# A change to a kernel

A Trainium2 kernel in raw Bass. Each change is traced through the code before it is run; then its result is given, and at the end why.

## The inputs

The reference program's inputs, by name, type and shape:

~~~text
L0_attn_u: float32 [2, 512, 256]
L0_attn_in_proj_kernel: float32 [256, 1288]
L0_attn_conv1d_weight: float32 [768, 4]
L0_attn_conv1d_bias: float32 [768]
L0_attn_dt_bias: float32 [8]
L0_attn_A_log: float32 [8]
L0_attn_D: float32 [8]
L0_attn_norm_weight: float32 [512]
L0_attn_out_proj_kernel: float32 [512, 256]
L0_ffn_in_gamma: float32 [256]
L0_ffn_in_beta: float32 [256]
L0_ffn_agg_w: float32 [256, 256]
L0_ffn_agg_b: float32 [256]
L0_ffn_pn_gamma: float32 [256]
L0_ffn_pn_beta: float32 [256]
L0_ffn_d1_w: float32 [256, 1024]
L0_ffn_d1_b: float32 [1024]
L0_ffn_d2_w: float32 [1024, 256]
L0_ffn_d2_b: float32 [256]
L0_ffn_bc_w: float32 [256, 256]
L0_ffn_bc_b: float32 [256]
L0_ffn_gate_w: float32 [256, 256]
L0_ffn_gate_b: float32 [256]
L0_ffn_out_gamma: float32 [256]
L0_ffn_out_beta: float32 [256]
~~~

## The kernel

This version passes the check below. Parts that the changes do not touch are left out, as marked.

~~~python
from contextlib import ExitStack
import concourse.bass as bass
from concourse import mybir
F32 = mybir.dt.float32
BF16 = mybir.dt.bfloat16
F32R = mybir.dt.float32r
AX = mybir.AxisListType
ALU = mybir.AluOpType
ACT = mybir.ActivationFunctionType
P = 128
def macaron_program(nc: bass.Bass, a, out):
    NB, L, D = a["u"].shape
    KT = D // P
    NT = NB * L // P
    NC = L // P
    DI, CW = a["out_proj"].shape[0], a["conv_w"].shape[1]
    NH = a["D"].shape[0]
    HD = DI // NH
    CD = a["conv_w"].shape[0]
    CT = CD // P
    XT = DI // P
    H = a["d1_w"].shape[1]
    HT = H // P
    STEPS = 4
    PAIRS = NT // 2
    LAST = [NC * (b + 1) - 1 for b in range(NB)]
    ORDER = [3, 0, 7, 1, 2, 4, 5, 6]
    EPS_LN, EPS_FFN = 1e-5, 1e-6
    with ExitStack() as ctx:
        def sb(name, shape, dt=F32):
            return ctx.enter_context(nc.sbuf_tensor(name, shape, dt))
        def sem(name):
            return ctx.enter_context(nc.semaphore(name))
        banks = [ctx.enter_context(nc.psum_tensor(f"bank{i}", [P, 512], F32)) for i in (0, 1)]
        seg_ps = ctx.enter_context(nc.psum_tensor("seg_ps", [P, 1024], F32))
        banks += [seg_ps[:, 0:512], seg_ps[:, 512:1024]]
        banks += [ctx.enter_context(nc.psum_tensor(f"bank{i}", [P, 512], F32)) for i in (4, 5, 6, 7)]
        bank = [x[:, :] for x in banks]
        x_sb = [sb(f"x{n}", [P, NT, D]) for n in range(3)]
        x_sb.append(x_sb[0])
        xn = sb("xn", [P, NT, D])
        NI = a["in_proj"].shape[1]
        with ExitStack() as in_proj_only:
# ... lines 44 to 50 stand in the diff
        seg_stat = sb("seg_stat", [P, NT, P], F32R)
        E_more = sb("E_more", [P, 4, NH, P])
        beyond_w_in = sb("beyond_w_in", [P, 2 * KT * NI - NT * P - 4 * NH * P])
        ident = sb("ident", [P, P])
        ones = sb("ones", [P, P])
        avg = sb("avg", [P, P])
        tri = sb("tri", [P, P])
        below = sb("below", [P, P], BF16)
        quarter = sb("quarter", [P, 9])
        q_all, q_plus, q_high, q_hi = [quarter[:, n:n + 1] for n in range(5, 9)]
        head_of_row = sb("head_of_row", [P, NH])
        tile_of_row = sb("tile_of_row", [P, 4])
        row_tiles = sb("row_tiles", [P, 16])
        ones_r = sb("ones_r", [P, P], F32R)
        mhalf = sb("mhalf", [P, 1])
        w_out = sb("w_out", [P, XT, D])
        w_gate = sb("w_gate", [P, KT, D])
        w_agg = sb("w_agg", [P, KT, D])
        w_bc = sb("w_bc", [P, KT, D])
        w_d1 = sb("w_d1", [P, 3, KT, H], BF16)
        w_d2 = sb("w_d2", [P, 3, HT, D], BF16)
        conv_w = sb("conv_w", [P, CT, CW])
        gate_b_parts = sb("gate_b_parts", [P, D], F32R)
        gam = sb("gam", [P, D])
        bet = sb("bet", [P, D])
        head_par = sb("head_par", [P, 3, NH])
        ROWS = [[("in_gamma", KT), ("in_beta", KT), ("agg_b", KT), ("pn_gamma", KT), ("pn_beta", KT)],
                [("d2_b", KT), ("d1_b", HT), ("norm_w", XT), ("conv_b", CT)]]
        row_at, n_rows = {}, [0, 0]
        for g, group in enumerate(ROWS):
            for name, n in group:
                row_at[name] = (g, n_rows[g], n)
                n_rows[g] += n
        rows = [yd[0:n_rows[g], 0, g * P:(g + 1) * P] for g in range(2)]
        xl = yd[0:NB * KT, 0, 2 * P:3 * P]
        cols = [sb(f"cols{g}", [P, n_rows[g]]) for g in range(2)]
        def col(name):
            g, at, n = row_at[name]
            return cols[g][:, at:at + n]
        OTHERS = [i for i in range(NT) if i not in LAST]
        PAIR = [[2 * g, 2 * g + 1] for g in range(PAIRS)]
        LN = [("in", PAIR[g], EPS_LN) for g in range(PAIRS)]
        LN_ORDER = [("out", 0), ("out", 1), ("mamba", 0), ("mamba", 1), ("out", 2), ("out", 3), ("mamba", 2), ("mamba", 3),
            ("in2", 0), ("in2", 1), ("in2", 2), ("in2", 3), ("in2", 4), ("in2", 5), ("out2", 0), ("in2", 6),
            ("in2", 7), ("out2", 1), ("out2", 2), ("out2", 3)]
        OUT1, MAMBA, IN2, OUT2 = {}, {}, {}, {}
        for kind, g in LN_ORDER:
            {"out": OUT1, "mamba": MAMBA, "in2": IN2, "out2": OUT2}[kind][g] = len(LN)
            LN.append({"out": ("out", PAIR[g % PAIRS], EPS_FFN), "mamba": ("mamba", PAIR[g % PAIRS], EPS_LN), "in2": ("in", [ORDER[g]], EPS_LN),
                       "out2": ("out", ORDER[2 * (g % PAIRS):2 * (g % PAIRS) + 2], EPS_FFN)}[kind])
        LN_TILES = [g[1] for g in LN]
        LN_EPS = [g[2] for g in LN]
        bn_before = [sum(len(t) for t in LN_TILES[:k]) for k in range(len(LN_TILES) + 1)]
        bn = sb("bn", [P, bn_before[-1], 6])
        mv = sb("mv", [P, bn_before[-1], 2])
        ve = sb("ve", [P, bn_before[-1]])
        rstd = sb("rstd", [P, bn_before[-1]])
        nb = sb("nb", [P, NT])
        nb_in = sb("nb_in", [P, NT])
        last_ve = sb("last_ve", [P, NB])
        last_rstd = sb("last_rstd", [P, NB])
        xnn = sb("xnn", [P, NB, D])
        sz = sb("sz", [P, NT, DI])
        sg, o = sz[:, :, 0:D], sz[:, :, D:2 * D]
        xcol = sb("xcol", [P, KT, NB])
        xc_col = sb("xc_col", [P, KT, NB])
        xsq = sb("xsq", [P, KT, NB])
        xg = sb("xg", [P, KT, NB + 1])
        c0 = sb("c0", [P, KT])
        th = sb("th", [P, NB, KT, NB])
        T = sb("T", [P, KT, 7, NB])
        Hh = sb("Hh", [P, HT, 3, NB])
        d2b = sb("d2b", [P, KT, 3, NB])
        def high(t):
            return t.bitcast(BF16)[:, :, :, 1::2]
        T_high, H_high, d2b_high = high(T[:, :, :, :]), high(Hh[:, :, :, :]), high(d2b[:, :, :, :])
        ident_b = sb("ident_b", [P, P], BF16)
        centre = sb("centre", [P, 3, P], BF16)
        mu = sb("mu", [P, 2, NB])
        m2 = sb("m2", [P, NB])
        moments = sb("moments", [P, 2, NB])
        vs = sb("vs", [P, NB])
        rs = sb("rs", [P, NB])
        gW = sb("gW", [P, HT])
        c1 = sb("c1", [P, HT])
        c1_half = sb("c1_half", [P, HT])
        gWm = sb("gWm", [P, HT, NB])
        hc = sb("hc", [P, HT, NB])
        hs = sb("hs", [P, HT, NB])
        hb = sb("hb", [P, HT, NB])
        warm = sb("warm", [P, 1])
        bc_b_parts = sb("bc_b_parts", [P, D], F32R)
        cv = sb("cv", [P, 3, L])
        flat_cv = cv[:, :, :].rearrange("p t n -> p (t n)")
        uT = flat_cv[:, 0:2 * DI].rearrange("p (s t n) -> p s t n", s=2, n=P)
        usq = flat_cv[:, 2 * DI:3 * DI]
        xc = sb("xc", [P, CT, NB * L])
        flat_xc = xc[:, :, :].rearrange("p t n -> p (t n)")
        raw = [flat_xc[:, q * KT * H // 2:(q + 1) * KT * H // 2] for q in range(4)]
        xnT1 = flat_xc[:, 2 * KT * H:2 * KT * H + KT * NT * P].rearrange("p (t n) -> p t n", t=KT)
        AT_IN, AT_MEAN, AT_VAR, AT_DOWN, HW = 0, 8, 24, 32, 8
        def part(q, c):
            w = (w_d1, w_d2)[q // 2][:, c, :, :].rearrange("p t n -> p (t n)")
            n = KT * H // 2
            return w[:, q % 2 * n:(q % 2 + 1) * n]
        N64 = NT * NH
        dtv = sb("dtv", [P, NT, NH])
        dtn = sb("dtn", [P, NT, NH])
        dte = sb("dte", [P, NT, NH])
        dtl = sb("dtl", [P, NT, NH])
        dt = sb("dt", [P, NT, NH])
        ea = sb("ea", [P, NH])
        dA = sb("dA", [P, NT, NH])
        cs = sb("cs", [P, NT, NH])
        tot = dte
        ecs = sb("ecs", [P, NT, NH])
        dec = sb("dec", [P, NT, NH])
        rest, erest = dtn, dtl
        wd = sb("wd", [P, NT, NH])
        QT = NT // 2
        cs_hi = sb("cs_hi", [P, 2, P], F32R)
        cs_rows = sb("cs_rows", [P, 2, P])
        seg_mov = sb("seg_mov", [P, 2, NH, P], F32R)
        E_Sd = sb("E_Sd", [P, 2 * NH * P + 2 * DI])
        E_first = E_Sd[:, 0:2 * NH * P].rearrange("p (j h l) -> p j h l", j=2, h=NH)
        Sd = E_Sd[:, 2 * NH * P:].rearrange("p (j n) -> p j n", j=2)
        raw_in = E_Sd[:, 0:KT * NI].rearrange("p (t n) -> p t n", t=KT)
        E_BUFFERS = 6
        def E(p):
            j = p % E_BUFFERS
            return E_first[:, j, :, :] if j < 2 else E_more[:, j - 2, :, :]
        after = sb("after", [P, P])
        Bt = sb("Bt", [P, 2, P])
        cs4 = Bt
        rows_gate_b = Bt[0:2, :, :].rearrange("o a p -> o (a p)")
        rows_bc_b = yd[0:2, 1, 0:D]
        bc_b_low = yd[0:2, 1, D:2 * D]
        xt = sb("xt", [P, NT, DI])
        w_rest = [xt[:, 2 * q:2 * q + 2, :].rearrange("p t n -> p (t n)") for q in range(4)]
        xw = sb("xw", [P, 2, DI])
        XDT_ORDER = [0, 1, 2, 4, 3, 5, 6, 7]
        S_first = x_sb[0][:, :, :].rearrange("p t n -> p (t n)").rearrange("p (s n) -> p s n", n=DI)
        ss = sb("ss", [P, NT])
        se = sb("se", [P, NT])
        sr = sb("sr", [P, NT])
        ld_xl, ld_agg, ld_gate, ld_bc, ld_aff, ld_head, ld_in, ld_conv, ld_out = map(
            sem, "ld_xl ld_agg ld_gate ld_bc ld_aff ld_head ld_in ld_conv ld_out".split())
        ld_rows = [sem(f"ld_rows{g}") for g in range(2)]
        ld_x = [sem(f"ld_x{b}") for b in range(NB)]
        ld_d = [sem(n) for n in ("ld_d1_first", "ld_d1_second", "ld_d2_first", "ld_d2_second")]
        consts_zeroed, consts_done, gamma_ready, beta_ready, out_scaled = map(
            sem, "consts_zeroed consts_done gamma_ready beta_ready out_scaled".split())
        rows_T, cols_ready = map(sem, "rows_T cols_ready".split())
        bn_done, ag_done, ve_done, rstd_done, nb_done, nb_in_done, xn_first, xn_mamba, xn2_done, xnn_done = map(
            sem, "bn_done ag_done ve_done rstd_done nb_done nb_in_done xn_first xn_mamba xn2_done xnn_done".split())
        last_ve_done, last_rstd_done = map(sem, "last_ve_done last_rstd_done".split())
        xnT_ps, xnT_done, gate_ps, sg_done = map(sem, "xnT_ps xnT_done gate_ps sg_done".split())
        w_in_hi, w_in_lo, xnT_hi, xnT_lo = map(sem, "w_in_hi w_in_lo xnT_hi xnT_lo".split())
        xnT2_ps, xnT2_done, gate2_ps, sg2_done = map(sem, "xnT2_ps xnT2_done gate2_ps sg2_done".split())
        w_hi, w_left, w_mid, w_lo = map(sem, "w_hi w_left w_mid w_lo".split())
        centre_done, d2b_done, warm_done = map(sem, "centre_done d2b_done warm_done".split())
        xl_ps, xl_done, beta_in_done, xg_done = map(sem, "xl_ps xl_done beta_in_done xg_done".split())
# ... lines 213 to 240 left out
        def every_partition(v):
            return as_row(v).to_broadcast([P, v.shape[0]])
        def all_of(n):
            return 16 * n
        STATES = [i for i in range(NT) if i % NC < NC - 1]
        Z_ORDER = [3, 0, 7, 1, 2, 4, 5, 6]
        def state(i):
            n = STATES.index(i)
            return S_first[:, n, :] if n < NT // 2 else S_more[:, n - NT // 2, :]
# ... lines 250 to 268 left out
        def _(sp):
# ... lines 270 to 278 left out
            for h in range(2):
                rows_of = a["d2_w"][h * H // 2:(h + 1) * H // 2, :]
                sp.dma_start(raw[2 + h].rearrange("p (t n) -> p t n", n=D), rows_of.rearrange("(t p) n -> p t n", p=P)).then_inc(ld_d[2 + h], 16)
            for b in range(NB):
                sp.dma_start(x_sb[0][:, NC * b:NC * (b + 1), :], x_tiles[:, NC * b:NC * (b + 1), :]).then_inc(ld_x[b], 16)
            sp.dma_start(rows_gate_b, as_row(a["gate_b"]).to_broadcast([2, D])).then_inc(ld_gate, 16)
            sp.dma_start(gam[:, :], every_partition(a["out_gamma"])).then_inc(ld_aff, 16)
            sp.dma_start(bet[:, :], every_partition(a["out_beta"])).then_inc(ld_aff, 16)
            for n, name in enumerate(("dt_bias", "A_log", "D")):
# ... lines 288 to 290 left out
            sp.dma_start(rows_bc_b, as_row(a["bc_b"]).to_broadcast([2, D])).then_inc(ld_bc, 16)
            sp.dma_start(w_bc[:, :, :], a["bc_w"].rearrange("(t p) n -> p t n", p=P)).then_inc(ld_bc, 16)
            sp.dma_start(raw_in, a["in_proj"].rearrange("(t p) n -> p t n", p=P)).then_inc(ld_in, 16)
            sp.dma_start(w_out[:, :, :], a["out_proj"].rearrange("(t p) n -> p t n", p=P)).then_inc(ld_out, 16)
            for p, i in enumerate(ORDER):
                sp.wait_ge(x_done, NT + p + 1)
                sp.dma_start(out_tiles[:, i, :], x_sb[3][:, i, :]).then_inc(stored, 16)
            sp.wait_ge(stored, all_of(NT))
        @block.gpsimd
        def _(pool):
            for t, v in ((ident, 0.0), (ones, 1.0), (avg, 1.0 / D), (tri, 1.0), (after, 1.0), (mhalf, -0.5)):
# ... lines 302 to 304 left out
            pool.memset(T[:, :, 3, :], 1.0).then_inc(rows_zeroed, 1)
# ... lines 306 to 312 left out
            def inv_root(dst, src, n):
                return pool.tensor_tensor(dst, src, mhalf[:, 0:1].to_broadcast([P, n]), ALU.pow)
# ... lines 315 to 321 left out
            def add_beta(x, part):
                pool.wait_ge(beta_ready, 1)
                pool.tensor_tensor(x[:, part, :], x[:, part, :],
                                   bet[:, :].unsqueeze(1).to_broadcast([P, part.stop - part.start, D]), ALU.add).then_inc(xb_done, 1)
# ... lines 326 to 341 left out
            def seg_moving(g):
                pool.wait_ge(row_of, 8)
                pool.wait_ge(cs_rows_done, 5)
                pool.tensor_tensor(seg_mov[:, g, :, :], cs_rows[:, g, :].unsqueeze(1).to_broadcast([P, NH, P]),
                                   head_of_row[:, :].unsqueeze(2).to_broadcast([P, NH, P]), ALU.mult).then_inc(mov_done, 1)
            def seg_stationary(g):
                pool.wait_ge(z_ps, NT)
                pool.wait_ge(proj_ps, NB * CT)
                pool.wait_ge(cs_rows_done, 5)
                pool.tensor_tensor(seg_stat[:, QT * g:QT * (g + 1), :], cs_hi[:, g, :].bitcast(F32).unsqueeze(1).to_broadcast([P, QT, P]),
                                   tile_of_row[:, :].unsqueeze(2).to_broadcast([P, QT, P]), ALU.mult).then_inc(stat_done, 1)
            def per_head(dst, src, w):
                return pool.tensor_tensor(dst.rearrange("p (h q) -> p h q", h=NH), src.rearrange("p (h q) -> p h q", h=NH),
                                          w.unsqueeze(2).to_broadcast([P, NH, HD]), ALU.mult)
            def x_scaled(i):
                pool.wait_ge(xt_done, i + 1)
                pool.tensor_tensor(by_channel_head(x_by_D(i)), xt[:, i, :].rearrange("p (t a q) -> p t a q", t=XT, q=HD),
                                   head_par[:, 2, :].rearrange("p (t a) -> p t a", t=XT).unsqueeze(3).to_broadcast([P, XT, NH // XT, HD]),
# ... lines 360 to 383 left out
            def add_xn2(p):
                i = ORDER[p]
                pool.wait_ge(ob_done, NT + p + 1)
# ... lines 387 to 461 left out
        def _(act):
# ... lines 463 to 473 left out
            def gate(i):
                act.wait_ge(gate_ps, i + 1)
                act.activation(sg[:, i, :], bank[(2, 3, 6, 7)[i % 4]][:, 0:D], ACT.Tanh, scale=0.5).then_inc(sg_done, 1)
# ... lines 477 to 581 left out
            def evac_xnT2(p):
# ... lines 583 to 586 left out
                act.activation(xnT2[:, p % 2, :, :], bank[1][:, 0:D].rearrange("p (t n) -> p t n", t=KT), ACT.Copy)\
                   .then_inc(xnT2_done, 1)
            def gate2(p):
                act.wait_ge(gate2_ps, p + 1)
                act.activation(sg[:, ORDER[p], :], bank[2 + p % 2][:, 0:D], ACT.Tanh, scale=0.5).then_inc(sg2_done, 1)
# ... lines 592 to 705 left out
        def _(pe):
# ... lines 707 to 735 left out
            def gate(i):
# ... lines 737 to 743 left out
                dst = bank[(2, 3, 6, 7)[i % 4]][:, 0:D]
# ... lines 745 to 761 left out
                last.then_inc(xl_ps, 1)
            def thought_in():
                pe.wait_ge(xnn_done, NB)
                pe.wait_ge(Bt_done, len(STATES))
                for b in range(NB):
                    for t in range(KT):
                        last = pe.matmul(bank[5][:, AT_IN + t * NB + b:AT_IN + t * NB + b + 1], xnn[:, b, t * P:(t + 1) * P], ident[:, P - 1:P],
                                         start=True, stop=True)
                last.then_inc(last_ps, 1)
            def thought_agg(f):
                if f == 0:
                    pe.wait_ge(ld_agg, 16)
                    pe.wait_ge(beta_in_done, 1)
                pe.wait_ge(xg_done, f + 1)
                if f == 1:
                    pe.wait_ge(conv_done, (CW - 1) * NB * CT)
                width = NB + 1 if f == 0 else NB
                for m in range(KT):
                    at = m * (NB + 1)
                    for t in range(KT):
                        last = pe.matmul(bank[4][:, at:at + width], w_agg[:, t, m * P:(m + 1) * P], xg[:, t, 0:width],
                                         start=(t == 0), stop=(t == KT - 1))
                last.then_inc(agg_ps, 1)
            def first_mean(f):
                pe.wait_ge(th0_done, NB + f)
                for t in range(KT):
                    last = average(AT_MEAN, t, th[:, f, t, :])
                last.then_inc(mean0_ps, 1)
            def bias_of_hidden(t):
                pe.wait_ge(ld_d[t], 16)
                pe.wait_ge(cols_ready, 1)
                for m in range(HT):
                    last = pe.matmul(bank[6][:, t * HT + m:t * HT + m + 1], raw[t][:, m * P:(m + 1) * P], col("pn_beta")[:, t:t + 1],
                                     start=True, stop=True)
                last.then_inc(c1_ps, 1)
            def means(f, s):
                n = STEPS * f + s
                pe.wait_ge(sq_lo, n + 1)
                if n == 0:
                    pe.wait_ge(centre_done, 4)
                    pe.wait_ge(rows_zeroed, 3)
                for t in range(KT):
                    last = pe.matmul(bank[5][:, AT_MEAN:AT_MEAN + 7 * NB], centre[:, 2, :], T_high[:, t, :, :], start=(t == 0), stop=(t == KT - 1))
                last.then_inc(mean_ps, 1)
            def up(f, s):
                n = STEPS * f + s
                if n == 0:
                    pe.wait_ge(w_lo, 2 * KT)
                    pe.wait_ge(d2b_done, 3)
                    pe.wait_ge(c0_done, 1)
                width = 4 if n == 0 else 3
                for m in range(HT):
                    for c in range(3):
                        for t in range(KT):
                            last = pe.matmul(bank[4][:, m * HW:m * HW + width * NB], w_d1[:, c, t, m * P:(m + 1) * P], T_high[:, t, 0:width, :],
                                             start=(c == 0 and t == 0), stop=(c == 2 and t == KT - 1))
                last.then_inc(h_ps, 1)
            def carried(f, s):
                pe.wait_ge(moments_done, STEPS * f + s + 1)
                both = bank[5][:, AT_DOWN:AT_DOWN + KT * 3 * NB]
                pe.matmul(both, ident_b[:, :], d2b_high[:, :, :, :], start=True, stop=False)
                for m in range(KT):
                    for t in range(KT):
                        pe.matmul(both[:, m * 3 * NB:(m + 1) * 3 * NB], centre[:, 0 if t == m else 1, :], T_high[:, t, 0:3, :], start=False, stop=False)
            def down(f, s):
                n = STEPS * f + s
                pe.wait_ge(h_lo, n + 1)
                if n == 0:
                    pe.wait_ge(w_lo, 8)
                for m in range(KT):
                    for c in range(3):
                        for t in range(HT):
                            last = pe.matmul(bank[5][:, AT_DOWN + m * 3 * NB:AT_DOWN + (m + 1) * 3 * NB], w_d2[:, c, t, m * P:(m + 1) * P],
                                             H_high[:, t, :, :], start=False, stop=(m == KT - 1 and c == 2 and t == HT - 1))
                last.then_inc(d2_ps, 1)
            def spread_bias(f):
                pe.wait_ge(ld_bc, all_of(2))
                pe.wait_ge(bc_b_done, 3)
                pe.matmul(bank[4], ones_r[:, :], bc_b_parts[:, :].unsqueeze(1).to_broadcast([P, NB, D]), start=True, stop=False)
            def spread(f):
# ... lines 842 to 848 stand in the diff
            bias_of_hidden(0)
            thought_agg(0)
            turn_rows(1)
            first_mean(0)
            for s in range(STEPS):
                means(0, s)
                up(0, s)
                carried(0, s)
                if s == 0:
                    bias_of_hidden(1)
                if s == 2:
                    turn(0, 0)
                if s == 3:
                    turn(0, 1)
                down(0, s)
            def idle_products(n):
                for _ in range(n):
                    pe.matmul(bank[5], ident_b[:, :], w_d1[:, 0, 0, 0:512], start=True, stop=True)
            def dt_products(tiles):
                base = DI + CD
                pe.wait_ge(w_in_lo, KT)
                for i in tiles:
                    pe.wait_ge(xnT_lo, i // 2 + 1)
                    tok = slice(i * P, (i + 1) * P)
                    dst = bank[5][:, i * 2 * NH:(i + 1) * 2 * NH]
                    for t in range(KT):
                        pe.matmul(dst, xnT[:, 0, t, tok], w_in[:, :, t, base:base + NH], start=(t == 0), stop=False)
                        last = pe.matmul(dst[:, 0:NH], xnT[:, 1, t, tok], w_in[:, 0, t, base:base + NH], start=False, stop=(t == KT - 1))
                    last.then_inc(dt_ps, 1)
            PARTS = ((0, 0), (0, 1), (1, 0))
            def project(n):
                b, ct = divmod(n, CT)
                if n < 2:
                    pe.wait_ge(sg_done, 5 + n)
                elif n == 2:
                    pe.wait_ge(ob_done, NT)
                else:
                    pe.wait_ge(conv_done, (CW - 1) * (n - 2))
                pe.wait_ge(w_in_lo, KT)
                pe.wait_ge(xnT_lo, (b + 1) * NC // 2)
                for t in range(KT):
                    for w, x in PARTS:
                        last = pe.matmul(bank[(2, 3, 4)[n % 3]], w_in[:, w, t, DI + ct * P:DI + (ct + 1) * P], xnT[:, x, t, b * L:(b + 1) * L],
                                         start=(t == 0 and w + x == 0), stop=(t == KT - 1 and w == 1))
                last.then_inc(proj_ps, 1)
            def gate_z(n):
                after_last_reader(6 + n % 2, "z", n)
                if n < 2:
                    pe.wait_ge(sg_done, 7 + n)
                pe.wait_ge(w_in_lo, KT)
                i = Z_ORDER[n]
                pe.wait_ge(xnT_lo, i // 2 + 1)
                for t in range(KT):
                    for x, w in PARTS:
                        last = pe.matmul(bank[6 + n % 2], xnT[:, x, t, i * P:(i + 1) * P], w_in[:, w, t, 0:DI],
                                         start=(t == 0 and w + x == 0), stop=(t == KT - 1 and x == 1))
                last.then_inc(z_ps, 1)
            def sums():
                pe.wait_ge(dA_done, 1)
                moving = dA[:, :, :].rearrange("p t h -> p (t h)")
                pe.matmul(bank[5][:, 0:N64], tri[:, :], moving, start=True, stop=True)
                pe.matmul(bank[5][:, N64:2 * N64], ones[:, :], moving, start=True, stop=True).then_inc(cs_ps, 1)
            def turn_x(i):
                pe.wait_ge(xc_done, CT * (i // NC) + XT)
                after_last_reader(i % 2, "x", i)
                for t in range(XT):
                    last = pe.transpose(bank[i % 2][:, t * P:(t + 1) * P], xc[:, t, i * P:(i + 1) * P], ident[:, :])
                last.then_inc(xt_ps, 1)
            def turn_B(n):
                i = STATES[n]
                pe.wait_ge(xc_done, CT * (i // NC) + XT + 1)
                if n > 0:
                    pe.wait_ge(Bt_done, n)
                else:
                    pe.wait_ge(cs_done, 2)
                    pe.wait_ge(rest_done, 1)
                pe.transpose(bank[5][:, 0:P], xc[:, XT, i * P:(i + 1) * P], ident[:, :]).then_inc(Bt_ps, 1)
            def new_state(n):
                pe.wait_ge(xw_done, n + 1)
                pe.wait_ge(Bt_done, n + 1)
                after_last_reader(6 + n % 2, "state", n)
                pe.matmul(bank[6 + n % 2], Bt[:, n % 2, :], xw[:, n % 2, :], start=True, stop=True).then_inc(st_ps, 1)
            def segments(p):
# ... lines 932 to 942 left out
                for j in range(2):
                    last = pe.matmul(bank[2 + j], ident_b[:, :], below[:, :].unsqueeze(1).to_broadcast([P, 4, P]), start=False, stop=True)
# ... lines 945 to 963 left out
            def within_chunk(p):
# ... lines 965 to 967 left out
                for h in range(NH):
# ... lines 969 to 977 left out
            def project_out(p):
# ... lines 979 to 981 left out
                for t in range(XT):
                    last = pe.matmul(bank[7][:, 0:D], uT[:, p % 2, t, :], w_out[:, t, :],
# ... lines 984 to 992 left out
            def gate2(p):
                pe.wait_ge(xnT2_done, p + 1)
                if p < 2:
                    pe.wait_ge(E_done, NT)
                else:
                    pe.wait_ge(sg2_done, p - 1)
                dst = bank[2 + p % 2][:, 0:D]
# ... lines 1000 to 1152 left out
        def _(dve):
# ... lines 1154 to 1167 left out
            wide = lambda v: v.unsqueeze(2).to_broadcast([P, v.shape[1], NB])
# ... lines 1169 to 1182 left out
            over_t = lambda v: v.unsqueeze(1).to_broadcast([P, KT, NB])
# ... lines 1184 to 1190 left out
            def last_columns():
# ... lines 1192 to 1200 left out
                dve.tensor_copy(xg[:, :, NB:NB + 1], col("in_beta").unsqueeze(2)).then_inc(beta_in_done, 1)
# ... lines 1202 to 1210 left out
                dve.wait_ge(agg_ps, 1)
                dve.tensor_tensor(c0[:, :], agg_out[:, :, NB], col("agg_b"), ALU.add).then_inc(c0_done, 1)
                dve.wait_ge(c0_done, 1)
                dve.wait_ge(rs_done, 1)
                for b in range(NB):
                    dve.scalar_tensor_tensor(out=th[:, 0, :, b], in0=agg_out[:, :, b], scalar=rs[:, b:b + 1], in1=c0[:, :], op0=ALU.mult,
                                             op1=ALU.add).then_inc(th0_done, 1)
            def hidden_bias():
                dve.wait_ge(c1_ps, 2)
                dve.tensor_tensor(c1_half[:, :], bank[6][:, 0:HT], col("d1_b"), ALU.add).then_inc(c1_done, 1)
                dve.wait_ge(c1_done, 1)
                dve.tensor_tensor(c1[:, :], bank[6][:, HT:2 * HT], c1_half[:, :], ALU.add).then_inc(c1_done, 1)
            def second_thought():
                dve.wait_ge(agg_ps, 2)
                dve.tensor_tensor(th[:, 1, :, :], agg_out[:, :, 0:NB], wide(c0[:, :]), ALU.add).then_inc(th0_done, 1)
            def thought_centred(f):
                dve.wait_ge(mean0_ps, f + 1)
                mean = bank[5][:, AT_MEAN:AT_MEAN + NB]
                dve.tensor_tensor(T[:, :, 0, :], th[:, f, :, :], over_t(mean), ALU.subtract).then_inc(th_done, 1)
                dve.tensor_copy(mu[:, 0, :], mean).then_inc(mu_done, 1)
            def thoughts(f, s):
                return (STEPS + 1) * f + s + 1
            def step_parts(f, s):
                n = STEPS * f + s
                now = T[:, :, 0, :]
                dve.wait_ge(th_done, thoughts(f, s))
                dve.tensor_tensor(T[:, :, 1, :], now, T_high[:, :, 0, :], ALU.subtract).then_inc(t_left, 1)
                dve.tensor_tensor(T[:, :, 4, :], now, now, ALU.mult).then_inc(sq_done, 1)
                dve.wait_ge(t_left, n + 1)
                dve.tensor_tensor(T[:, :, 2, :], T[:, :, 1, :], T_high[:, :, 1, :], ALU.subtract).then_inc(t_lo, 1)
                dve.wait_ge(sq_done, n + 1)
                dve.tensor_tensor(T[:, :, 5, :], T[:, :, 4, :], T_high[:, :, 4, :], ALU.subtract).then_inc(sq_left, 1)
                dve.wait_ge(sq_left, n + 1)
                dve.tensor_tensor(T[:, :, 6, :], T[:, :, 5, :], T_high[:, :, 5, :], ALU.subtract).then_inc(sq_lo, 1)
            def step_mean(f, s):
                n = STEPS * f + s
                sums = bank[5][:, AT_MEAN:AT_MEAN + 2 * HW].rearrange("p (k r) -> p k r", k=2)[:, :, 0:3 * NB]
                dve.wait_ge(mean_ps, n + 1)
                dve.tensor_reduce(moments[:, :, :], sums.rearrange("p k (c b) -> p k b c", c=3), AX.X, ALU.add).then_inc(moments_done, 1)
                dve.wait_ge(moments_done, n + 1)
                dve.tensor_tensor(m2[:, :], moments[:, 0, :], moments[:, 0, :], ALU.mult).then_inc(m2_done, 1)
                dve.wait_ge(mu_done, thoughts(f, s))
                dve.tensor_tensor(mu[:, (s + 1) % 2, :], moments[:, 0, :], mu[:, s % 2, :], ALU.add).then_inc(mu_done, 1)
                dve.wait_ge(m2_done, n + 1)
                dve.scalar_tensor_tensor(out=vs[:, :], in0=moments[:, 1, :], scalar=EPS_FFN, in1=m2[:, :], op0=ALU.add,
                                         op1=ALU.subtract).then_inc(vs_done, 1)
            def step_shift(n):
                dve.wait_ge(moments_done, n + 1)
                dve.wait_ge(gW_done, 1)
                dve.tensor_tensor(gWm[:, :, :], gW[:, :].unsqueeze(2).to_broadcast([P, HT, NB]),
                                  moments[:, 0, :].unsqueeze(1).to_broadcast([P, HT, NB]), ALU.mult).then_inc(gWm_done, 1)
            def step_sum(n):
                dve.wait_ge(h_ps, n + 1)
                hidden = bank[4][:, 0:HT * HW].rearrange("p (m r) -> p m r", m=HT)[:, :, 0:3 * NB]
                dve.tensor_reduce(hs[:, :, :], hidden.rearrange("p m (c j) -> p m j c", c=3), AX.X, ALU.add).then_inc(hs_done, 1)
                if n == 0:
                    dve.tensor_copy(gW[:, :], bank[4][:, 0:HT * HW].rearrange("p (m r) -> p m r", m=HT)[:, :, 3 * NB]).then_inc(gW_done, 1)
                    step_shift(0)
            def step_hidden(n):
                dve.wait_ge(hs_done, n + 1)
                dve.wait_ge(gWm_done, n + 1)
                dve.tensor_tensor(hc[:, :, :], hs[:, :, :], gWm[:, :, :], ALU.subtract).then_inc(hc_done, 1)
                dve.wait_ge(hc_done, n + 1)
                dve.wait_ge(rs_done, n + 2)
                dve.wait_ge(c1_done, 2)
                for b in range(NB):
                    dve.scalar_tensor_tensor(out=hb[:, :, b], in0=hc[:, :, b], scalar=rs[:, b:b + 1], in1=c1[:, :], op0=ALU.mult,
                                             op1=ALU.add).then_inc(hb_done, 1)
            def step_gelu(n):
                dve.wait_ge(gelu_done, n + 1)
                dve.tensor_tensor(Hh[:, :, 1, :], Hh[:, :, 0, :], H_high[:, :, 0, :], ALU.subtract).then_inc(h_left, 1)
                dve.wait_ge(h_left, n + 1)
                dve.tensor_tensor(Hh[:, :, 2, :], Hh[:, :, 1, :], H_high[:, :, 1, :], ALU.subtract).then_inc(h_lo, 1)
            def step_end(f, s):
                n = STEPS * f + s
                dve.wait_ge(d2_ps, n + 1)
                dve.tensor_reduce(T[:, :, 0, :], bank[5][:, AT_DOWN:AT_DOWN + KT * 3 * NB].rearrange("p (t c b) -> p t b c", t=KT, c=3),
                                  AX.X, ALU.add).then_inc(th_done, 1)
            def repeat_thought(f):
                dve.wait_ge(th_done, thoughts(f, STEPS))
# ... lines 1291 to 1297 stand in the diff
                dve.scalar_tensor_tensor(out=o[:, i, :], in0=sg[:, i, :], scalar=1.0, in1=bank[4][:, b * D:(b + 1) * D],
                                         op0=ALU.add, op1=ALU.mult).then_inc(ob_done, 1)
            def out_centred(k):
                dve.wait_ge(gamma_ready, 1)
                for n, i in enumerate(LN_TILES[k]):
                    dve.scalar_tensor_tensor(out=o[:, i, :], in0=o[:, i, :], scalar=mv[:, bn_before[k] + n, 0:1], in1=gam[:, :],
                                             op0=ALU.subtract, op1=ALU.mult).then_inc(og_done, 1)
            def out_added(before, k):
                dve.wait_ge(rstd_done, k + 1)
                for n, i in enumerate(LN_TILES[k]):
                    dve.wait_ge(og_done, before + n + 1)
                    dve.wait_ge(xb_first, i + 1)
                    at = bn_before[k] + n
                    dve.scalar_tensor_tensor(out=x_sb[1][:, i, :], in0=o[:, i, :], scalar=rstd[:, at:at + 1],
                                             in1=x_sb[0][:, i, :], op0=ALU.mult, op1=ALU.add).then_inc(x_done, 1)
            def centred_2(p):
                i, at = ORDER[p], bn_before[OUT2[p // 2]] + p % 2
                dve.scalar_tensor_tensor(out=o[:, i, :], in0=o[:, i, :], scalar=mv[:, at, 0:1], in1=gam[:, :],
                                         op0=ALU.subtract, op1=ALU.mult).then_inc(og_done, 1)
            def added_2(p):
                i, at = ORDER[p], bn_before[OUT2[p // 2]] + p % 2
                dve.wait_ge(rstd_done, OUT2[p // 2] + 1)
                dve.wait_ge(og_done, NT + p + 1)
                dve.wait_ge(xb_done, p + 1)
                dve.scalar_tensor_tensor(out=x_sb[3][:, i, :], in0=o[:, i, :], scalar=rstd[:, at:at + 1],
                                         in1=x_sb[2][:, i, :], op0=ALU.mult, op1=ALU.add).then_inc(x_done, 1)
            tiles_of = lambda t: lambda n, i: t[:, i, :]
            x = x_sb[0]
            def first_bn(i):
                dve.wait_ge(ld_x[i // NC], 16)
                dve.bn_stats(bn[:, i, :], x[:, i, :]).then_inc(bn_done, 1)
            def first_ve(g):
                for i in PAIR[g]:
                    dve.wait_ge(bn_done, i + 1)
                    dve.bn_aggr(mv[:, i, :], bn[:, i, :]).then_inc(ag_done, 1)
                dve.wait_ge(ag_done, 2 * g + 2)
                dve.tensor_scalar(ve[:, 2 * g:2 * g + 2], mv[:, 2 * g:2 * g + 2, 1], EPS_LN, None, ALU.add).then_inc(ve_done, 1)
            def first_bias(g):
                dve.wait_ge(rstd_done, g + 1)
                dve.scalar_tensor_tensor(out=nb_in[:, 2 * g:2 * g + 2], in0=mv[:, 2 * g:2 * g + 2, 0], scalar=-1.0, in1=rstd[:, 2 * g:2 * g + 2],
                                         op0=ALU.mult, op1=ALU.mult).then_inc(nb_in_done, 1)
            def low_in(t):
                dve.wait_ge(w_in_hi, t + 1)
                dve.tensor_tensor(w_in[:, 1, t, :], raw_in[:, t, :], w_in[:, 0, t, :].bitcast(F32), ALU.subtract).then_inc(w_in_lo, 1)
            def tile_beta(i):
                dve.wait_ge(beta_ready, 1)
                dve.wait_ge(xn_first, i + 1)
                dve.tensor_tensor(x[:, i, :], x[:, i, :], bet[:, :], ALU.add).then_inc(xb_first, 1)
            def gate_bias():
                dve.wait_ge(ld_gate, all_of(2))
                dve.wait_ge(consts_done, 3)
                dve.wait_ge(rows_zeroed, 1)
                dve.tensor_scalar(gate_b_parts[0:2, :], rows_gate_b, -1.0, None, ALU.mult).then_inc(gate_b_done, 1)
                dve.wait_ge(gate_b_done, 1)
                dve.scalar_tensor_tensor(out=gate_b_parts[0:2, :], in0=gate_b_parts[0:2, :].bitcast(F32), scalar=after[0:2, 0:1],
                                         in1=rows_gate_b, op0=ALU.mult, op1=ALU.add).then_inc(gate_b_done, 1)
            def broadcast_bias():
                dve.wait_ge(ld_bc, all_of(2))
                dve.wait_ge(rows_zeroed, 2)
                dve.tensor_scalar(bc_b_low, rows_bc_b, 0.5, None, ALU.mult).then_inc(bc_b_done, 1)
                dve.tensor_scalar(bc_b_parts[0:2, :], rows_bc_b, -0.5, None, ALU.mult).then_inc(bc_b_done, 1)
                dve.wait_ge(bc_b_done, 2)
                dve.scalar_tensor_tensor(out=bc_b_parts[0:2, :], in0=bc_b_parts[0:2, :].bitcast(F32), scalar=after[0:2, 0:1],
                                         in1=bc_b_low, op0=ALU.mult, op1=ALU.add).then_inc(bc_b_done, 1)
            def row_constants():
                dve.tensor_reduce(head_of_row[:, :], ident[:, :].rearrange("p (j h) -> p h j", h=NH), AX.X, ALU.add).then_inc(row_of, 1)
                dve.tensor_reduce(row_tiles[:, :], ident[:, :].rearrange("p (j h) -> p j h", h=NH), AX.X, ALU.add).then_inc(row_of, 1)
                dve.tensor_scalar(below[:, :], tri[:, :], -1.0, 1e30, ALU.add, ALU.mult).then_inc(row_of, 1)
                dve.tensor_reduce(quarter[:, 0:4], ident[:, :].rearrange("p (q n) -> p q n", q=4), AX.X, ALU.add).then_inc(row_of, 1)
            def row_signs():
                dve.wait_ge(row_of, 4)
                dve.tensor_reduce(tile_of_row[:, :], row_tiles[:, :].rearrange("p (r t) -> p t r", t=QT), AX.X, ALU.add).then_inc(row_of, 1)
                dve.tensor_reduce(quarter[:, 6:8], quarter[:, 0:4].rearrange("p (q n) -> p q n", q=2), AX.X, ALU.add).then_inc(row_of, 1)
                dve.tensor_tensor(quarter[:, 4:6], quarter[:, 0:2], quarter[:, 2:4], ALU.subtract).then_inc(row_of, 1)
                dve.wait_ge(row_of, 7)
                dve.tensor_tensor(q_hi, quarter[:, 4:5], q_all, ALU.subtract).then_inc(row_of, 1)
            centring()
            last_columns()
            without_high(0, 0, 1024)
            without_high(1, 0, 1024)
# ... lines 1378 to 1453 left out
            by_tile = lambda v: v.unsqueeze(1).to_broadcast([P, NT, NH])
            flat = lambda v: v[:, :, :].rearrange("p t h -> p (t h)")
            def dt_start():
                dve.wait_ge(ld_head, all_of(3))
                dve.wait_ge(dt_ps, NT)
                sums = bank[5][:, 0:2 * N64].rearrange("p (t c h) -> p t c h", t=NT, c=2)
# ... lines 1460 to 1471 left out
            heads = lambda v: v.rearrange("p (h q) -> p h q", h=NH)
# ... lines 1473 to 1481 left out
            def sums():
                dve.wait_ge(cs_ps, 1)
                dve.tensor_copy(flat(cs), bank[5][:, 0:N64]).then_inc(cs_done, 1)
                dve.tensor_copy(cs4[:, :, :].rearrange("p g (r n) -> p g r n", r=4),
                                bank[5][:, 0:N64].rearrange("p (g n) -> p g n", g=2).unsqueeze(2).to_broadcast([P, 2, 4, N64 // 2])).then_inc(cs_done, 1)
# ... lines 1487 to 1510 left out
            def weighted_x(n):
# ... lines 1512 to 1516 left out
                dve.tensor_tensor(heads(xw[:, n % 2, :]), heads(bank[i % 2]), wd[:, i, :].unsqueeze(2).to_broadcast([P, NH, HD]), ALU.mult)\
                   .then_inc(xw_done, 1)
            def decayed_state(n):
# ... lines 1520 to 1522 left out
                dve.tensor_tensor(heads(Sd[:, n % 2, :]), heads(state(i - 1)), dec[:, i, :].unsqueeze(2).to_broadcast([P, NH, HD]),
# ... lines 1524 to 1532 left out
            def weights(p):
                dve.wait_ge(E_done, p + 1)
                dve.wait_ge(G_ps, p + 1)
                dve.tensor_tensor(E(p), E(p), bank[1][:, 0:P].unsqueeze(1).to_broadcast([P, NH, P]), ALU.mult)\
                   .then_inc(M_done, 1)
            def residual(p):
# ... lines 1539 to 1541 left out
                dve.scalar_tensor_tensor(out=x_sb[2][:, i, :], in0=bank[7][:, 0:D], scalar=sr[:, i:i + 1],
# ... lines 1543 to 1566 left out
            def state_part(p):
# ... lines 1568 to 1572 left out
                dve.tensor_tensor(heads(yo[:, offs(p) % 2, :]), heads(bank[7]), ecs[:, i, :].unsqueeze(2).to_broadcast([P, NH, HD]), ALU.mult)\
# ... lines 1574 to 1806 left out
_SHORT = {
    "u": "L0_attn_u", "in_proj": "L0_attn_in_proj_kernel", "conv_w": "L0_attn_conv1d_weight", "conv_b": "L0_attn_conv1d_bias",
    "dt_bias": "L0_attn_dt_bias", "A_log": "L0_attn_A_log", "D": "L0_attn_D", "norm_w": "L0_attn_norm_weight",
# ... lines 1810 to 1830 left out
~~~

## The check

Each version is built for the chip and then run in the instruction-level simulator with its race detector on. The run must end, and the outputs must be finite and agree with the reference within bounds. A version can fail by a data race, a semaphore race, a deadlock, NaN or inf, wrong values, a read of memory that it has not written, or a refusal by the build. The simulator fills memory that was never written with NaN and refuses most reads of bytes that still belong to an earlier tile.

## Change 1, to the kernel above

~~~diff
--- before.py
+++ after.py
@@ -44,7 +44,7 @@
             xnT = in_proj_only.enter_context(nc.sbuf_tensor("xnT", [P, 2, KT, NT * P], F32R))
             w_in = in_proj_only.enter_context(nc.sbuf_tensor("w_in", [P, 2, KT, NI], F32R))
         xnT2 = sb("xnT2", [P, 2, KT, P])
-        th_rep = sb("th_rep", [P, KT, NB, P])
+        th_half = sb("th_half", [P, NB, KT])
         yo = sb("yo", [P, 2, DI])
         S_more = sb("S_more", [P, 2, DI])
         yd = sb("yd", [P, 2, DI])
@@ -842,7 +842,7 @@
                 pe.wait_ge(rep_done, NB * (f + 1))
                 for b in range(NB):
                     for t in range(KT):
-                        last = pe.matmul(bank[4][:, b * D:(b + 1) * D], th_rep[:, t, b, :], w_bc[:, t, :], start=False,
+                        last = pe.matmul(bank[4][:, b * D:(b + 1) * D], th_half[:, b, t:t + 1].to_broadcast([P, P]), w_bc[:, t, :], start=False,
                                          stop=(b == NB - 1 and t == KT - 1))
                 last.then_inc(bc_ps, 1)
             last_in()
@@ -1291,7 +1291,7 @@
                 dve.wait_ge(mu_done, thoughts(f, STEPS))
                 mean = mu[:, STEPS % 2, :]
                 for b in range(NB):
-                    dve.tensor_scalar(th_rep[:, :, b, :], T[:, :, 0, b].unsqueeze(2).to_broadcast([P, KT, P]), mean[:, b:b + 1], 0.5,
+                    dve.tensor_scalar(th_half[:, b, :], T[:, :, 0, b], mean[:, b:b + 1], 0.5,
                                       ALU.add, ALU.mult).then_inc(rep_done, 1)
             def gated(i):
                 b = i // NC
~~~

### Trace

1. The hunks.
   - Allocation: `th_rep [P, KT, NB, P]` becomes `th_half [P, NB, KT]`, between `xnT2` and `yo`.
   - PE `spread`: the stationary operand becomes `th_half[:, b, t:t + 1].to_broadcast([P, P])`, into `bank[4]`, with `rep_done` and `bc_ps` unchanged.
   - DVE `repeat_thought`: the output becomes `th_half[:, b, :]` and the input `T[:, :, 0, b]`. There are still NB increments of `rep_done`.

2. Sizes. `bank[4][:, b * D:(b + 1) * D]` with 512 columns and the all-column bias product give NB·D = 512. `NC`, `ORDER` and the `LAST` users give NT = 8. With NB = 2, D = 256 and KT = 2. `sz[:, :, D:2 * D]` and the full-bank `gate_z` output give DI = 512. Four heads of 128 columns per segment bank, with two banks, give NH = 8. A CD of 768 (DI plus two 128-wide blocks B and C) gives NI = 512 + 768 + 8 = 1288.

3. DVE operand check. For b = 0 the input is [P, 2] (stride over t) and the output is [P, 2] at floats 0..1 of `th_half`; for b = 1 it is floats 2..3. The scalar `mean[:, b:b + 1]` is [P, 1]. The value is 0.5·(T + mean), as before. Shapes agree.

4. PE operand check. Does a repeated column give the same product? Old `th_rep[:, t, b, :]` held 128 copies of one value. The new pattern reads that float 128 times with a free step of 0, partitions still from dim 0. Indices [b, t] match the writer. `pe.wait_ge(rep_done, NB * (f + 1))` is 2 for f = 0 and 4 for f = 1, met by both writes. This closes.

5. Allocation. `xnT` and `w_in` are entered in `in_proj_only`, an inner `with` that ends before `xnT2`. What follows is therefore laid over their bytes. Per partition, in floats, relative to `xnT`: `xnT` is 2·2·1024 = 4096, at 0..4096. `w_in` is 2·2·1288 = 5152, at 4096..9248.

6. Old overlay: `xnT2` 512, `th_rep` 512, `yo` 1024, `S_more` 1024, `yd` 1024. The sum is 4096, exactly `xnT`. Then `seg_stat` 1024, `E_more` 4·8·128 = 4096, and `beyond_w_in` 5152 − 1024 − 4096 = 32. The sum is 5152, exactly `w_in`. `ident` began at 9248, just past the live weights. The formula of `beyond_w_in` has no term for `th_rep`, so the filler depends on the first group still summing to 4096.

7. New overlay: `th_half` is 4 floats. Is the missing 508 made up anywhere? `beyond_w_in` keeps its formula, so it is still 32. Without padding: `yo` 516..1540, `S_more` ..2564, `yd` ..3588, `seg_stat` ..4612, `E_more` ..8708, `beyond_w_in` ..8740. Then `ident` 8740..8868, `ones` ..8996, `avg` ..9124, `tri` ..9252. A few bytes of alignment padding would not absorb about 2 KB.

8. Who writes there? `low_in(t)` writes `w_in[:, 1, t, :]`. For t = 0 that is 6672..7960, clear of `ident`. For t = 1 it is 7960..9248, over all of `ident`, `ones`, `avg` and nearly all of `tri`. Its only wait is `dve.wait_ge(w_in_hi, t + 1)`. Nothing there waits for PE readers of `ident`.

9. Are PE reads of `ident` ordered against it? `w_in_lo` is waited for at `dt_products`, `project` and `gate_z`. Before `dt_products`, PE runs `turn_rows(1)` and `turn(0, 0)`, `turn(0, 1)` inside the step loop. Their bodies are left out, but transposes in this kernel take `ident[:, :]`. A DVE write waiting only for converted weights can meet PE reads of `ident` that no earlier DVE wait covers. The Trainium skill's overview says engines run in parallel and are synchronized only through semaphores. The exact place of the `low_in` calls is left out, so some pair may be ordered through step semaphores.

10. Later reads follow the overwrite: `turn_x` transposes with `ident`, and `sums()` multiplies by `tri` and `ones`. They come after `w_in_lo` waits, so the bytes they read hold low weight parts, not constants. Even with no race, the states and cumulative sums could not come out right. Conversely, if constants survived there, the weights would not.

11. Other shifts. `seg_stat` now begins at 3588, over the tail of `xnT` as well. `seg_stationary` waits for `z_ps` at NT and `proj_ps` at NB·CT, the ends of both readers' products, so this closes. `E_more` moves within `w_in`; its guard is left out.

12. Forecast. The arithmetic of the change is sound, but the constants now share bytes with live `w_in`. The overwrite is certain; the unordered `low_in(1)` write against PE use of the constants should be reported first as a data race, with a read refused by the simulator the alternative if every pair is ordered.

Verdict before the run: it fails with a data race (chance of passing: 3 in 100).

### Result

The version failed with a data race.

~~~text
RaceCondition: Single-core race (core 0)
READ(ident) without proper synchronization with prior op WRITE(w_in) which is DVE instruction #146, but this READ is only synchronized with DVE instructions through #132.
Prior Instruction I-2710 : DVE TensorTensor wait:S[w_in_hi]>=2 out=[dt.float32r@w_in_set+3864:[[5152, 128], [1, 1288]]] in=[dt.float32@E_Sd_set+1288:[[3072, 128], [1, 1288]], dt.float32@w_in_set+1288:[[5152, 128], [1, 1288]]] op=AluOpType.subtract  update:S[w_in_lo]++1
Current Instruction I-1210 :  PE Matmult wait:S[xn_first]>=8 out=[dt.float32@bank1_set:[[512, 128], [1, 128]]] in=[dt.float32@ident_set:[[128, 128], [1, 128]], dt.float32@xn_set+1536:[[2048, 128], [1, 128]]] start_tensor_calc=True stop_tensor_calc=True is_transpose=True tile_size=(128, 128) tile_position=(0, 0) 
  F
~~~

## Trying a fix

Steps 7 to 9 found this. I-2710, DVE #146, writes `w_in+3864`, which is `w_in[:, 1, 1, :]`. I-1210 reads `ident` to transpose `xn+1536`, ordered only through DVE #132. The message is cut after "F". Reserving 512 floats at `th_half` also restores `yo` through `tri`; enlarging `beyond_w_in` would not.

~~~diff
--- before.py
+++ after.py
@@ -45,5 +45,5 @@
             w_in = in_proj_only.enter_context(nc.sbuf_tensor("w_in", [P, 2, KT, NI], F32R))
         xnT2 = sb("xnT2", [P, 2, KT, P])
-        th_half = sb("th_half", [P, NB, KT])
+        th_half = sb("th_half", [P, KT * NB * P])[:, 0:NB * KT].rearrange("p (b t) -> p b t", b=NB)
         yo = sb("yo", [P, 2, DI])
         S_more = sb("S_more", [P, 2, DI])
~~~

The allocation is 512 floats again, so the first group sums to 4096 and `ident` starts at 9248, past `w_in`. The view keeps four values and the repeated stationary column. A separate filler could have been shifted by alignment; one tensor cannot. The values sit within bytes that `th_rep` used, under the same waits. What remains is the zero-step stationary operand, whose values the first fault may have hidden; it should pass. Chance of passing: 90 in 100.

The patched version passed the check.

The run confirms, though not on a chip, that restoring the 512-float span cures the overlap and that the zero-step stationary operand gives right values. No wait is added. The patch gives up the 508 floats, but keeps the four-value write and repeated column. Adding 508 floats to `beyond_w_in` instead would put `ident` through `tri` past `w_in` again, but would leave `yo` through `E_more` shifted.

## Why change 1 failed

The rule comes from the code's layout: once `in_proj_only` has closed, its bytes are given out again while `xnT` and `w_in` are still in use, so the constants must start past the live weights. Before the change the exact sum of sizes protected them, not a wait. A chip would be harmed too (not run): the bytes are shared, and the Trainium skill's overview page says engines synchronize only through semaphores.

The trace in hindsight. The forecast was right. Steps 7 and 8 decided it and hold: the constants slid back under the second low-part write. Step 9 rested on left-out bodies and call places; the result settles that a PE transpose reading `ident` is unordered with `low_in(1)`. Step 11 speaks of "both readers", but besides `project` and `gate_z`, `dt_products` also reads `xnT` and `w_in`; whether the write of `seg_stat` is ordered after it rests on PE's program order or on the wait for `cs_rows_done`, whose producers are left out. Step 11 also left the guard of `E_more` open; in the patched version `E_more` is back at its old place, so the run does not test that guard at the shifted one. Step 10's later reads were not reached, since the race was reported first; in the patched version the overwrite is gone.

To carry over. When a buffer inside a hand-laid overlay shrinks, add up every later allocation against the end of the buffer underneath. Check whether each padding formula counted on the old size, and find what live write now reaches the buffers that slid back.
